# A change to a kernel

A Trainium2 kernel in raw Bass. Each change is traced through the code before it is run; then its result is given, and at the end why.

## The inputs

From the reference program:

~~~python
kernel_name = 'mk_xattn_seq_d2_seqx_r2_5af85a'
~~~

The reference program's inputs, by name, type and shape:

~~~text
x: float32 [16, 256, 512]
ctx_1024: float32 [16, 256, 512]
L0_xattn_ln1_g: float32 [512]
L0_xattn_ln1_b: float32 [512]
L0_xattn_ln2_g: float32 [512]
L0_xattn_ln2_b: float32 [512]
L0_xattn_ln3_g: float32 [512]
L0_xattn_ln3_b: float32 [512]
L0_xattn_a1_wq: float32 [512, 512]
L0_xattn_a1_wk: float32 [512, 512]
L0_xattn_a1_wv: float32 [512, 512]
L0_xattn_a1_wo: float32 [512, 512]
L0_xattn_a1_bo: float32 [512]
L0_xattn_a2_wq: float32 [512, 512]
L0_xattn_a2_wk: float32 [512, 512]
L0_xattn_a2_wv: float32 [512, 512]
L0_xattn_a2_wo: float32 [512, 512]
L0_xattn_a2_bo: float32 [512]
L0_xattn_ff_w1: float32 [512, 4096]
L0_xattn_ff_b1: float32 [4096]
L0_xattn_ff_w2: float32 [2048, 512]
L0_xattn_ff_b2: float32 [512]
L0_xattn_d_q1: float32 [1]
L0_xattn_d_k1: float32 [1]
L0_xattn_d_v1: float32 [1]
L0_xattn_d_w1: float32 [1]
L0_xattn_d_q2: float32 [1]
L0_xattn_d_k2: float32 [1]
L0_xattn_d_v2: float32 [1]
L0_xattn_d_w2: float32 [1]
L1_xattn_ln1_w: float32 [512]
L1_xattn_ln1_b: float32 [512]
L1_xattn_ln2_w: float32 [512]
L1_xattn_ln2_b: float32 [512]
L1_xattn_Wq: float32 [512, 512]
L1_xattn_bq: float32 [512]
L1_xattn_Wk: float32 [512, 512]
L1_xattn_bk: float32 [512]
L1_xattn_Wv: float32 [512, 512]
L1_xattn_bv: float32 [512]
~~~

## The kernel

This version passes the check below. Parts that the changes do not touch are left out, as marked.

~~~python
from contextlib import ExitStack
import concourse.bass as bass
from concourse import mybir
P = 128
ALU = mybir.AluOpType
ACT = mybir.ActivationFunctionType
F32 = mybir.dt.float32
BF16 = mybir.dt.bfloat16
F32R = mybir.dt.float32r
AX_X = mybir.AxisListType.X
B, TOK, D = 16, 256, 512
TT = TOK // P
KC = D // P
H0, DH0 = 16, 32
H1, DH1 = 8, 64
FF = 2048
FC = FF // P
GROUPS = H0 // 2
EPS = 1e-5
SCALE0 = DH0 ** -0.5
SCALE1 = DH1 ** -0.5
ROUND = 12582912.0
QMIN, QMAX, WMAX = -128.0, 127.0, 255.0
NAMES = ["x", "ctx_1024"] + ["L0_xattn_" + n for n in (
# ... lines 25 to 28 left out
def build(nc, t, out):
    ctx = ExitStack()
    def sb(stack, name, shape, dt=F32):
        return stack.enter_context(nc.sbuf_tensor(name, shape, dt))
    def ps(stack, name, shape, dt=F32):
        return stack.enter_context(nc.psum_tensor(name, shape, dt))
    def sem(name):
        return ctx.enter_context(nc.semaphore(name))
    with ctx:
# ... lines 38 to 40 left out
        mid = nc.dram_tensor("mid_dram", (B, P, TT, D), F32).ap()
# ... lines 42 to 70 left out
        def load_consts(sp):
            def load(dst, src):
                sp.dma_start(dst, src).then_inc(consts_loaded, 16)
                n_consts[0] += 16
            for n, dst in cols.items():
                load(dst[:], t[n])
            load(ff_b1[:], t["ff_b1"])
            for n, dst in rows.items():
                load(dst[:], t[n].partition_broadcast(P))
            for i, n in enumerate(("d_q1", "d_k1", "d_v1", "d_w1", "d_q2", "d_k2", "d_v2", "d_w2")):
                load(deltas[:, i:i + 1], t[n].partition_broadcast(P))
        N_CONSTS = 16 * (len(cols) + 1 + 4 + 8)
        def w_view(w):
            return w.rearrange("(k p) n -> p k n", p=P)
        def ln_sems(tag):
            return {k: sem(f"{tag}_{k}") for k in ("bn_stats_done", "moments_done", "vare_done", "rstd_done",
                                                   "xhat_done")}
        def ln_stats(dve, s, src, n):
            for j in range(TT):
                nc.vector.bn_stats(bn[:, j, :], src[:, j, :]).then_inc(s["bn_stats_done"], 1)
            dve.wait_ge(s["bn_stats_done"], TT * (n + 1))
            nc.vector.memset(spacer[:], 0.0)
            for j in range(TT):
                nc.vector.bn_aggr(mv[:, j, :], bn[:, j, :]).then_inc(s["moments_done"], 1)
        def ln_rstd(pool, s, n):
            pool.wait_ge(s["moments_done"], TT * (n + 1))
            nc.gpsimd.tensor_tensor(vare[:], mv[:, :, 1], eps[:], ALU.add).then_inc(s["vare_done"], 1)
            pool.wait_ge(s["vare_done"], n + 1)
            nc.gpsimd.tensor_tensor(rstd[:], vare[:], neghalf[:], ALU.pow).then_inc(s["rstd_done"], 1)
        def ln_xhat(dve, s, src, dst, n):
            dve.wait_ge(s["rstd_done"], n + 1)
            for j in range(TT):
                nc.vector.tensor_scalar(dst[:, j, :], src[:, j, :], mv[:, j, 0:1], rstd[:, j:j + 1],
                                        ALU.subtract, ALU.mult).then_inc(s["xhat_done"], 1)
        def transpose_chunks(bank, src, j):
            for c in range(2):
                for tt in range(TT):
                    k = 2 * j + c
                    last = nc.tensor.transpose(bank[:, c * TOK + tt * P:c * TOK + (tt + 1) * P],
                                               src[:, tt, k * P:(k + 1) * P], ident[:])
            return last
        def by_channel(bank, w, xT, j):
            for c in range(2):
                m = 2 * j + c
                for k in range(KC):
                    last = nc.tensor.matmul(bank[:, c * TOK:(c + 1) * TOK], w[:, k, m * P:(m + 1) * P], xT[:, k, :],
                                            start=(k == 0), stop=(k == KC - 1))
            return last
        def by_token(bank, w, xT, j):
            for k in range(KC):
                last = nc.tensor.matmul(bank[:], xT[:, k, j * P:(j + 1) * P], w[:, k, :],
                                        start=(k == 0), stop=(k == KC - 1))
            return last
        def split_matmul(acc, lhs, rhs, start, stop):
            for i, (l, r) in enumerate(((0, 0), (0, 1), (1, 0))):
                last = nc.tensor.matmul(acc, lhs(l), rhs(r), start=(start and i == 0), stop=(stop and i == 2))
            return last
        def by_channel_split(bank, w, xT, j):
            for c in range(2):
                m = 2 * j + c
                for k in range(KC):
                    last = split_matmul(bank[:, c * TOK:(c + 1) * TOK], lambda l: w[:, l, k, m * P:(m + 1) * P],
                                        lambda r: xT[:, r, k, :], k == 0, k == KC - 1)
            return last
        def by_token_split(bank, w, xT, j):
            for k in range(KC):
                last = split_matmul(bank[:], lambda l: xT[:, l, k, j * P:(j + 1) * P], lambda r: w[:, r, k, :],
                                    k == 0, k == KC - 1)
            return last
        def affine_act(dst, bank, j, g, b, done):
            for c in range(2):
                k = 2 * j + c
                last = nc.scalar.activation(dst[:, k, :], bank[:, c * TOK:(c + 1) * TOK], ACT.Identity,
                                            bias=b[:, k:k + 1], scale=g[:, k:k + 1])
            last.then_inc(done, 1)
        def affine_dve(dst, bank, j, g, b, done):
            for c in range(2):
                k = 2 * j + c
                last = nc.vector.tensor_scalar(dst[:, k, :], bank[:, c * TOK:(c + 1) * TOK], g[:, k:k + 1],
                                               b[:, k:k + 1], ALU.mult, ALU.add)
            last.then_inc(done, 1)
        PHASE2_FILLS = {0: [("q1", 0)], 1: [("q1", 1)], 2: [("k1", 0)], 3: [("k1", 1)], 4: [("o1", 0)],
                        5: [("o1", 1)], 6: [("v1", 0)], 7: [("ctxT", 0), ("ctxT", 1), ("v1", 1)]}
        PHASE1_FILLS = {0: [("h2T", 0), ("h2T", 1), ("k2", 0)], 1: [("q2", 0)], 2: [("q2", 1)], 3: [("k2", 1)],
                        4: [("o2", 0)], 5: [("o2", 1)], 6: [("v2", 0)], 7: [("hT", 0), ("hT", 1), ("v2", 1)]}
        def without(fills, *names):
            return {g: [f for f in fs if f[0] not in names] for g, fs in fills.items()}
        def listed(*phases):
            return [f for fills in phases for g in range(GROUPS) for f in fills.get(g, [])]
        def both(*names):
            return [(n, j) for n in names for j in range(2)]
        FIRST_FILLS = without(PHASE1_FILLS, "o2")
        ORDER = {
            "first": both("hT@0", "q1@0", "k1@0", "v1@0", "ctxT", "o1", "hT@1", "q1@1", "k1@1", "v1@1")
            + listed(FIRST_FILLS),
            "loop": listed(PHASE2_FILLS, PHASE1_FILLS),
            "peeled": listed(PHASE2_FILLS, without(PHASE1_FILLS, "hT")),
            "last": listed({4: [("o1", 0)], 5: [("o1", 1)], 7: both("ctxT")}) + both("o2")
            + listed(without(PHASE1_FILLS, "hT", "o2")) + both("o2@15"),
        }
        ROUNDS = B - 3
        def bank_of(stage, name, j):
            return 1 - j if name == "q2" else j
        def fills_of(stage, bank):
            return [f for f in ORDER[stage] if bank_of(stage, *f) == bank]
        def before(stage, b, name, j):
            bank = bank_of(stage, name, j)
            n = fills_of(stage, bank).index((name, j))
            if stage != "first":
                n += len(fills_of("first", bank))
                n += len(fills_of("loop", bank)) * (b if stage == "loop" else ROUNDS)
            if stage == "last":
                n += len(fills_of("peeled", bank))
            return n
        QUANTISED = ("q1", "k1", "v1", "q2", "k2", "v2")
        def kind_of(name):
            return name.split("@")[0]
        def quantised_before(stage, b, name, j):
            def those(s):
                return [f for f in ORDER[s] if kind_of(f[0]) in QUANTISED]
            n = those(stage).index((name, j))
            if stage != "first":
                n += len(those("first")) + len(those("loop")) * (b if stage == "loop" else ROUNDS)
            if stage == "last":
                n += len(those("peeled"))
            return n
        class Phase:
            def __init__(self, a, n, stage, b, fills, q_at, v_at, o_fill=None):
                self.a, self.n, self.stage, self.b, self.fills = a, n, stage, b, fills
                self.q_at, self.v_at, self.o_fill = q_at, v_at, o_fill
            def group(self, g):
                return GROUPS * self.n + g
            def steps(self, g):
                return self.fills.get(g, [])
        def at(stage, b, name, j):
            return (stage, b, name, j)
        def phase2(stage, b, n, fills, o_stage=None):
            if stage == "loop":
                base = 18 + 12 * b
            elif stage == "peeled":
                base = 18 + 12 * ROUNDS
            else:
                base = 18 + 12 * (ROUNDS + 1) + (6 if b == B - 1 else 0)
            return Phase(1, n, stage, b, fills, (base - 4, base - 2), base,
                         (stage, b, "o2" if isinstance(b, int) and b == B - 1 else "o1", 1))
        def phase1(stage, b, n, fills):
            base = 18 + 12 * (b if stage == "loop" else ROUNDS)
            return Phase(0, n, stage, b, fills, (base + 3, base + 4), base + 6, (stage, b, "o2", 1))
        TURNED = ("hT", "h2T", "ctxT")
        def turned_before(stage, b, name, j, kinds=TURNED):
            def those(s, fills=None):
                return [f[0] for f in (ORDER[s] if fills is None else fills)
                        if f[1] == 0 and kind_of(f[0]) in TURNED]
            n = 0
            if stage != "first":
                n += len(those("first")) + len(those("loop")) * (b if stage == "loop" else ROUNDS)
            if stage == "last":
                n += len(those("peeled"))
            here = those(stage, ORDER[stage][:ORDER[stage].index((name, j))])
            while here and kind_of(here[-1]) not in kinds:
                here.pop()
            return n + len(here)
        WEIGHTS = ("a1_wq", "a1_wk", "a1_wv", "a2_wk", "a2_wq", "a2_wv")
        W_CHUNKS = len(WEIGHTS) * KC
        STAGES = 2 * TT
        FIRST_CHUNKS = 3 * KC
        P_A = Phase(0, 0, "first", 0, {7: both("ctxT")}, (3, 4), 6)
        P_B = Phase(0, 1, "first", -1, FIRST_FILLS, (9, 10), 12, ("first", 0, "o1", 1))
        P_Y = phase2("last", B - 2, 30, {4: [("o1", 0)], 5: [("o1", 1)], 7: both("ctxT")})
        P_Z = phase2("last", B - 1, 31, {})
        def round_phases(stage, b):
            two_ = phase2(stage, b, 2 * b + 2, PHASE2_FILLS)
            fills = PHASE1_FILLS if stage == "loop" else without(PHASE1_FILLS, "hT")
            one_ = phase1(stage, b, 2 * b + 3, fills)
            if stage == "loop":
                prev = Phase(0, 2 * b + 1, "loop", b - 1, PHASE1_FILLS, None, 18 + 12 * b - 6, one_.o_fill)
            else:
                prev = phase1("loop", b - 1, 2 * b + 1, PHASE1_FILLS)
            return prev, two_, one_
        with ExitStack() as one:
            rows.update({n: sb(one, "r_" + n, [P, D]) for n in ("a1_bo", "a2_bo")})
            w1 = {n: sb(one, "w_" + n, [P, 2, KC, D], F32R) for n in WEIGHTS}
            wo = [sb(one, f"w_a{i + 1}_wo", [P, KC, D]) for i in range(2)]
            x_in = sb(one, "x_in", [P, TT, D])
            ctx_in = sb(one, "ctx_in", [P, TT, D])
            x_bo = sb(one, "x_bo", [P, TT, D])
            x1 = sb(one, "x1", [P, TT, D])
            x2 = sb(one, "x2", [P, TT, D])
            xhat = sb(one, "xhat", [P, TT, D])
            turned = sb(one, "turned", [P, KC, TOK])
            hT = sb(one, "hT", [P, 2, KC, TOK], F32R)
            ctxT = sb(one, "ctxT", [P, 2, KC, TOK], F32R)
            oT = sb(one, "oT", [P, KC, TOK])
            qT = [sb(one, f"qT{i}", [P, KC, TOK], BF16) for i in range(2)]
            kT = [sb(one, f"kT{i}", [P, KC, TOK], BF16) for i in range(2)]
            vQ = [sb(one, f"vQ{i}", [P, TT, D], BF16) for i in range(2)]
            shifted = sb(one, "shifted", [P, 2, D])
            e = sb(one, "e", [P, 2, 4, TOK])
            pq = sb(one, "pq", [P, 2, 4, TOK], BF16)
            pT = sb(one, "pT", [P, 2, 2, TT, TOK], BF16)
            negmax = sb(one, "negmax", [P, 2, 4])
            bias = sb(one, "bias", [P, 2, 4])
            sums = sb(one, "sums", [P, 2, 4])
            dsum = sb(one, "dsum", [P, 2, 4])
            rsum = sb(one, "rsum", [P, 2, 4])
            round_col = sb(one, "round_col", [P, 1])
            qk_scale4 = sb(one, "qk_scale4", [P, 2, 4])
            delta_w4 = sb(one, "delta_w4", [P, 2, 4])
            S = [ps(one, f"S{i}", [P, 2, 2, TOK]) for i in range(2)]
            T = ps(one, "T", [P, 2, TT, TOK], BF16)
            O = ps(one, "O", [P, 2, TOK])
            PJ = [ps(one, f"PJ{i}", [P, 512]) for i in range(2)]
            ln = ln_sems("ln")
            w_staged = [sem(f"w_staged{i}") for i in range(STAGES)]
            w_high_done = sem("w_high_done")
            w_low_done = sem("w_low_done")
            turned_high_done = sem("turned_high_done")
            turned_low_done = sem("turned_low_done")
            wo_loaded = [sem(f"wo_loaded{i}") for i in range(2)]
            x_loaded = sem("x_loaded")
            ctx_loaded = sem("ctx_loaded")
            x_bo_done = sem("x_bo_done")
            x1_bo_done = sem("x1_bo_done")
            x2_stored = sem("x2_stored")
            pj_filled = [sem(f"pj_filled{i}") for i in range(2)]
            pj_emptied = [sem(f"pj_emptied{i}") for i in range(2)]
            clipped = sem("clipped")
            quantised = sem("quantised")
            scores_done = sem("scores_done")
            max_done = sem("max_done")
            bias_done = sem("bias_done")
            exp_done = sem("exp_done")
            dsum_done = sem("dsum_done")
            rsum_done = sem("rsum_done")
            prob_scaled = sem("prob_scaled")
            prob_quantised = sem("prob_quantised")
            prob_transposed = sem("prob_transposed")
            pT_done = sem("pT_done")
            pv_done = sem("pv_done")
            oT_done = sem("oT_done")
            def stage_of(c):
                i = c % STAGES
                return (x1 if i < TT else x2)[:, i % TT, :]
            def act_weight_high(act, c):
                act.wait_ge(w_staged[c % STAGES], 16 * (c // STAGES + 1))
                nc.scalar.copy(w1[WEIGHTS[c // KC]][:, 0, c % KC, :], stage_of(c)).then_inc(w_high_done, 1)
            def dve_weight_low(dve, c):
                dve.wait_ge(w_high_done, c + 1)
                w = w1[WEIGHTS[c // KC]]
                nc.vector.tensor_tensor(w[:, 1, c % KC, :], stage_of(c), w[:, 0, c % KC, :],
                                        ALU.subtract).then_inc(w_low_done, 1)
            def chunks_beside(g):
                n = -(-(W_CHUNKS - FIRST_CHUNKS) // GROUPS)
                return range(FIRST_CHUNKS + n * g, min(FIRST_CHUNKS + n * (g + 1), W_CHUNKS))
            def wait_filled(eng, where):
                eng.wait_ge(pj_filled[bank_of(where[0], *where[2:])], before(*where) + 1)
            def wait_emptied(eng, where):
                eng.wait_ge(pj_emptied[bank_of(where[0], *where[2:])], before(*where) + 1)
            def ln_x1(b):
                return 2 * b + 2 if not (isinstance(b, int) and b == B - 1) else 2 * b + 1
            def ln_x(b):
                return 2 * b - 1
            def wait_weight(pe, name):
                pe.wait_ge(w_low_done, KC * (WEIGHTS.index(name) + 1))
            def pe_fill(pe, where):
# ... lines 336 to 339 left out
                if not (isinstance(n, int) and n == 0):
                    pe.wait_ge(pj_emptied[bank], n)
                if kind == "hT" or kind == "h2T":
                    seq = {"hT@0": 0, "hT@1": 1, "hT": b + 3, "h2T": b + 1}[name]
                    m = 0 if name == "hT@0" else (1 if name == "hT@1" else (ln_x(seq) if kind == "hT" else ln_x1(seq)))
                    pe.wait_ge(ln["xhat_done"], TT * (m + 1))
                    ins = transpose_chunks(PJ[bank], xhat, j)
                elif kind == "ctxT":
                    seq = 0 if stage == "first" else b + 1
                    pe.wait_ge(ctx_loaded, 16 * (seq + 1))
                    ins = transpose_chunks(PJ[bank], ctx_in, j)
                elif kind in ("o1", "o2"):
                    if stage == "first":
                        done = 1
                    elif name == "o2@15":
                        done = 32
                    elif stage == "last":
                        done = 30 if kind == "o1" else 31
                    else:
                        done = 2 * b + (2 if kind == "o1" else 3)
                    pe.wait_ge(oT_done, 2 * done)
                    if stage == "first":
                        pe.wait_ge(wo_loaded[0], 16)
                    ins = by_token(PJ[bank], wo[0 if kind == "o1" else 1], oT, j)
                else:
                    from_ctx = kind in ("k2", "v2")
                    pe.wait_ge(turned_low_done, 2 * turned_before(*where, ("ctxT",) if from_ctx else ("hT", "h2T")))
                    w = "a" + kind[1] + "_w" + kind[0]
                    if stage == "first":
                        wait_weight(pe, w)
                    ins = (by_token_split if kind[0] == "v" else by_channel_split)(
                        PJ[bank], w1[w], ctxT if from_ctx else hT, j)
                ins.then_inc(pj_filled[bank], 1)
            def pe_scores(pe, ph, g):
# ... lines 374 to 409 left out
            def pe_phase(pe, ph, prev, nxt):
                for g in range(GROUPS):
                    if g + 1 < GROUPS:
                        pe_scores(pe, ph, g + 1)
                    elif nxt:
                        pe_scores(pe, nxt, 0)
                    fills = ph.steps(g)
                    for name, j in fills:
                        if kind_of(name) in ("hT", "h2T", "ctxT"):
                            pe_fill(pe, at(ph.stage, ph.b, name, j))
                    if g >= 2:
# ... lines 421 to 427 left out
                    for name, j in fills:
                        if kind_of(name) not in ("hT", "h2T", "ctxT"):
                            pe_fill(pe, at(ph.stage, ph.b, name, j))
            def pe_drain(pe, ph):
                for g in range(3):
                    if g < 2:
                        pe_transpose_probs(pe, ph, g + GROUPS - 2)
                    pe_pv(pe, ph, g + GROUPS - 3)
            def act_shift(act, where):
                stage, b, name, j = where
                bank = bank_of(stage, name, j)
                wait_filled(act, where)
                n = quantised_before(*where)
                if not (isinstance(n, int) and n < 2):
                    act.wait_ge(quantised, n - 1)
                d = DELTA[kind_of(name)]
                nc.scalar.activation(shifted[:, bank, :], PJ[bank][:], ACT.Identity, bias=round_col[:, 0:1],
                                     scale=inv[:, d:d + 1]).then_inc(pj_emptied[bank], 1)
            def parts_of(where):
                return ctxT if kind_of(where[2]) == "ctxT" else hT
            def act_transposed(act, where):
                stage, b, name, j = where
                n = turned_before(*where)
                wait_filled(act, where)
                if not (isinstance(n, int) and n == 0):
                    act.wait_ge(turned_low_done, 2 * n)
                if kind_of(name) == "ctxT":
                    nc.scalar.copy(turned[:, 0:2, :], PJ[0][:].rearrange("p (c n) -> p c n", c=2)).then_inc(
                        pj_emptied[0], 1)
# ... lines 457 to 461 left out
            def act_exp(act, ph, g):
                n = ph.group(g)
                s = g % 2
                act.wait_ge(bias_done, n + 1)
                if not (isinstance(n, int) and n < 2):
                    act.wait_ge(prob_quantised, n - 1)
                for i in range(4):
                    nc.scalar.activation(e[:, s, i, :], S[s][:, i // 2, i % 2, :], ACT.Exp, bias=bias[:, s, i:i + 1],
                                         scale=qk_scale[:, ph.a:ph.a + 1],
                                         accum_out=sums[:, s, i:i + 1]).then_inc(exp_done, 1)
            def act_pT(act, ph, g):
                n = ph.group(g)
                act.wait_ge(prob_transposed, n + 1)
                if not (isinstance(n, int) and n < 2):
                    act.wait_ge(pv_done, n - 1)
                nc.scalar.copy(pT[:, g % 2], T[:]).then_inc(pT_done, 1)
            def act_oT(act, ph, half):
                act.wait_ge(pv_done, ph.group((half + 1) * GROUPS // 2))
                if half == 0 and ph.o_fill:
                    wait_filled(act, ph.o_fill)
                nc.scalar.activation(oT[:, 2 * half:2 * half + 2, :], O[:], ACT.Copy,
                                     scale=wv_scale[:, ph.a:ph.a + 1]).then_inc(oT_done, 1)
            def late(ph, prev, g):
                p, s = (ph, g - 1) if g else (prev, GROUPS - 1)
                if p is None:
                    return []
                return [at(p.stage, p.b, n, j) for n, j in p.steps(s) if kind_of(n) not in ("hT", "h2T", "ctxT")]
            def transposed(ph, g, j):
                return [at(ph.stage, ph.b, n, i) for n, i in ph.steps(g)
                        if kind_of(n) in ("hT", "h2T", "ctxT") and i == j]
            def act_phase(act, ph, prev):
                for g in range(GROUPS):
                    if ph is P_A:
                        for c in chunks_beside(g):
                            act_weight_high(act, c)
# ... lines 497 to 510 left out
            def act_drain(act, ph):
                for where in late(None, ph, 0):
                    act_shift(act, where)
                for g in range(2):
                    act_pT(act, ph, g + GROUPS - 2)
                act_oT(act, ph, 1)
# ... lines 517 to 526 left out
                nc.vector.tensor_scalar(dst, shifted[:, bank, :], ROUND, None, ALU.subtract).then_inc(quantised, 1)
            def dve_transposed(dve, where):
                stage, b, name, j = where
                n = turned_before(stage, b, name, 0)
                wait_filled(dve, where)
                if kind_of(name) == "ctxT":
                    nc.vector.tensor_copy(turned[:, 2:4, :], PJ[1][:].rearrange("p (c n) -> p c n", c=2)).then_inc(
                        pj_emptied[1], 1)
                else:
                    i = "2" if kind_of(name) == "h2T" else "1"
                    affine_dve(turned, PJ[1], 1, cols[f"ln{i}_g"], cols[f"ln{i}_b"], pj_emptied[1])
                wait_emptied(dve, where)
                parts = parts_of(where)
                nc.vector.tensor_copy(parts[:, 0, 2:4, :], turned[:, 2:4, :]).then_inc(turned_high_done, 1)
                dve.wait_ge(turned_high_done, 2 * (n + 1))
                nc.vector.tensor_tensor(parts[:, 1, 2:4, :], turned[:, 2:4, :], parts[:, 0, 2:4, :],
                                        ALU.subtract).then_inc(turned_low_done, 1)
            def dve_max(dve, ph, g):
                dve.wait_ge(scores_done, ph.group(g) + 1)
                nc.vector.tensor_reduce(negmax[:, g % 2, :], S[g % 2][:].rearrange("p i q n -> p (i q) n"), AX_X,
                                        ALU.max, negate=True).then_inc(max_done, 1)
            def dve_probs(dve, ph, g):
                n = ph.group(g)
                s = g % 2
                dve.wait_ge(dsum_done, n + 1)
                nc.vector.reciprocal(rsum[:, s, :], dsum[:, s, :]).then_inc(rsum_done, 1)
                dve.wait_ge(rsum_done, n + 1)
                for i in range(4):
                    nc.vector.tensor_scalar(e[:, s, i, :], e[:, s, i, :], rsum[:, s, i:i + 1], WMAX, ALU.mult,
                                            ALU.min).then_inc(prob_scaled, 1)
                dve.wait_ge(prob_scaled, 4 * (n + 1))
                if not (isinstance(n, int) and n < 2):
                    dve.wait_ge(prob_transposed, n - 1)
                nc.vector.tensor_scalar(pq[:, s], e[:, s], ROUND, ROUND, ALU.add,
                                        ALU.subtract).then_inc(prob_quantised, 1)
            def dve_residual(dve, where):
                stage, b, name, j = where
                seq = {"first": 0, "last": B - 1 if name in ("o1", "o2@15") else B - 2}.get(
                    stage, b + 1 if name == "o1" else b)
                wait_filled(dve, where)
                if name == "o1":
                    if j == 0:
                        dve.wait_ge(x_bo_done, seq + 1)
                        if stage != "first":
                            dve.wait_ge(x1_bo_done, seq)
                    src, dst = x_bo, x1
                else:
                    if j == 0:
                        dve.wait_ge(x1_bo_done, seq + 1)
                    src, dst = x2, x2
                nc.vector.tensor_tensor(dst[:, j, :], PJ[j][:], src[:, j, :], ALU.add).then_inc(pj_emptied[j], 1)
            def dve_ln_x1(dve, stage, b, m):
                for j in range(TT):
                    wait_emptied(dve, (stage, b, "o1", j))
                ln_stats(dve, ln, x1, m)
            def dve_phase(dve, ph, prev, nxt):
                for g in range(GROUPS):
                    if ph is P_A:
                        for c in chunks_beside(g):
                            dve_weight_low(dve, c)
                    if g + 1 < GROUPS:
                        dve_max(dve, ph, g + 1)
                    elif nxt:
                        dve_max(dve, nxt, 0)
                    for where in transposed(ph, g, 1):
                        dve_transposed(dve, where)
                    if g:
                        dve_probs(dve, ph, g - 1)
                    elif prev:
                        dve_probs(dve, prev, GROUPS - 1)
                    for where in late(ph, prev, g):
                        (dve_quantise if kind_of(where[2]) in QUANTISED else dve_residual)(dve, where)
                    if ("o1", 1) in ph.steps(5):
                        if g == 6:
                            dve_ln_x1(dve, ph.stage, ph.b, ln_x1(ph.b + 1))
                        if g == 7:
                            ln_xhat(dve, ln, x1, xhat, ln_x1(ph.b + 1))
                    if ("hT", 1) in ph.steps(7):
                        if g == 3:
                            dve.wait_ge(x_loaded, 16 * (ph.b + 4))
                            ln_stats(dve, ln, x_in, ln_x(ph.b + 3))
                        if g == 5:
                            ln_xhat(dve, ln, x_in, xhat, ln_x(ph.b + 3))
            def dve_drain(dve, ph):
                dve_probs(dve, ph, GROUPS - 1)
                for where in late(None, ph, 0):
                    dve_quantise(dve, where)
            def pool_bias(pool, ph, g):
                pool.wait_ge(max_done, ph.group(g) + 1)
                nc.gpsimd.tensor_tensor(bias[:, g % 2, :], negmax[:, g % 2, :], qk_scale4[:, ph.a, :],
                                        ALU.mult).then_inc(bias_done, 1)
            def pool_dsum(pool, ph, g):
                pool.wait_ge(exp_done, 4 * (ph.group(g) + 1))
                nc.gpsimd.tensor_tensor(dsum[:, g % 2, :], sums[:, g % 2, :], delta_w4[:, ph.a, :],
                                        ALU.mult).then_inc(dsum_done, 1)
            def pool_x_bo(pool, b):
                pool.wait_ge(x_loaded, 16 * (b + 1))
                for j in range(TT):
                    ins = nc.gpsimd.tensor_tensor(x_bo[:, j, :], x_in[:, j, :], rows["a1_bo"][:], ALU.add)
                ins.then_inc(x_bo_done, 1)
            def pool_x1_bo(pool, b):
                pool.wait_ge(x2_stored, 16 * b + 1)
                for j in range(TT):
                    ins = nc.gpsimd.tensor_tensor(x2[:, j, :], x1[:, j, :], rows["a2_bo"][:], ALU.add)
                ins.then_inc(x1_bo_done, 1)
            def pool_turned_low(pool, where):
                n = turned_before(*where)
                pool.wait_ge(turned_high_done, 2 * (n + 1))
                parts = parts_of(where)
                nc.gpsimd.tensor_tensor(parts[:, 1, 0:2, :], turned[:, 0:2, :], parts[:, 0, 0:2, :],
                                        ALU.subtract).then_inc(turned_low_done, 1)
            def pool_phase(pool, ph, nxt):
                for g in range(GROUPS):
                    if g + 1 < GROUPS:
                        pool_bias(pool, ph, g + 1)
                    elif nxt:
                        pool_bias(pool, nxt, 0)
                    for where in transposed(ph, g, 0):
                        pool_turned_low(pool, where)
                    if ph.a == 1 and g == 2 and ("o1", 1) in ph.steps(5):
                        pool_x1_bo(pool, ph.b)
                    pool_dsum(pool, ph, g)
                    if g == 6 and ("o1", 1) in ph.steps(5):
                        ln_rstd(pool, ln, ln_x1(ph.b + 1))
                        if ph.stage != "last":
                            for j in range(TT):
                                wait_emptied(pool, (ph.stage, ph.b, "o1", j))
                            pool_x_bo(pool, ph.b + 2)
                    if g == 3 and ("hT", 1) in ph.steps(7):
                        ln_rstd(pool, ln, ln_x(ph.b + 3))
            DELTA = {"q1": 0, "k1": 1, "v1": 2, "q2": 4, "k2": 5, "v2": 6}
            DEST = {"q1": qT[0], "k1": kT[0], "v1": vQ[0], "q2": qT[1], "k2": kT[1], "v2": vQ[1]}
            HEAVY0 = [("first", 0, n, j) for n in ("q1@0", "k1@0", "v1@0") for j in range(2)]
            HEAVY1 = [("first", 0, n, j) for n in ("q1@1", "k1@1", "v1@1") for j in range(2)]
            TAIL = [("last", B - 2, n, j) for g in range(GROUPS)
                    for n, j in without(PHASE1_FILLS, "hT", "o2").get(g, [])]
            with nc.Block() as block:
                @block.sync
                def _(sp):
                    sp.dma_start(x_in[:], x_v[0]).then_inc(x_loaded, 16)
                    load_consts(sp)
                    sp.dma_start(ctx_in[:], ctx_v[0]).then_inc(ctx_loaded, 16)
                    for c in range(W_CHUNKS):
                        if c >= STAGES:
                            sp.wait_ge(w_low_done, c - STAGES + 1)
                        k = c % KC
                        sp.dma_start(stage_of(c), t[WEIGHTS[c // KC]][k * P:(k + 1) * P, :]).then_inc(
                            w_staged[c % STAGES], 16)
                        if c == FIRST_CHUNKS:
                            sp.dma_start(wo[0][:], w_view(t["a1_wo"])).then_inc(wo_loaded[0], 16)
                    sp.dma_start(wo[1][:], w_view(t["a2_wo"])).then_inc(wo_loaded[1], 16)
                    sp.wait_ge(ln["xhat_done"], TT)
                    sp.wait_ge(x_bo_done, 1)
                    sp.dma_start(x_in[:], x_v[1]).then_inc(x_loaded, 16)
                    wait_filled(sp, ("first", 0, "ctxT", 1))
                    sp.dma_start(ctx_in[:], ctx_v[1]).then_inc(ctx_loaded, 16)
                    sp.wait_ge(ln["xhat_done"], 2 * TT)
                    sp.wait_ge(x_bo_done, 2)
                    sp.dma_start(x_in[:], x_v[2]).then_inc(x_loaded, 16)
                    def store(stage, b, name="o2"):
                        for j in range(TT):
                            wait_emptied(sp, (stage, b, name, j))
                        sp.dma_start(mid[B - 1 if name == "o2@15" else b], x2[:]).then_inc(x2_stored, 16)
                    with sp.Fori(0, ROUNDS) as b:
                        sp.wait_ge(x_bo_done, b + 3)
                        sp.dma_start(x_in[:], x_v[b + 3]).then_inc(x_loaded, 16)
                        wait_filled(sp, ("loop", b, "ctxT", 1))
                        sp.dma_start(ctx_in[:], ctx_v[b + 2]).then_inc(ctx_loaded, 16)
                        store("loop", b)
                    wait_filled(sp, ("peeled", ROUNDS, "ctxT", 1))
                    sp.dma_start(ctx_in[:], ctx_v[B - 1]).then_inc(ctx_loaded, 16)
                    store("peeled", ROUNDS)
                    store("last", B - 2)
                    store("last", B - 1, "o2@15")
                    sp.wait_ge(x2_stored, 16 * B + 1)
                @block.gpsimd
                def _(pool):
                    nc.gpsimd.memset(ident[:], 0.0).then_inc(ident_zeroed, 1)
                    pool.wait_ge(ident_zeroed, 1)
                    nc.gpsimd.affine_select(out=ident[:], in_=ident[:], compare_op=ALU.not_equal, fill=1.0, base=0,
                                            pattern=[[-1, P]], channel_multiplier=1).then_inc(ident_ready, 1)
                    nc.gpsimd.memset(neghalf[:], -0.5).then_inc(consts_set, 1)
                    nc.gpsimd.memset(credit[:], 0.0).then_inc(x2_stored, 1)
                    nc.gpsimd.memset(eps[:], EPS).then_inc(consts_set, 1)
                    pool.wait_ge(consts_set, 2)
                    ln_rstd(pool, ln, 0)
                    pool_turned_low(pool, ("first", 0, "hT@0", 0))
                    pool.wait_ge(consts_loaded, N_CONSTS)
                    pool_x_bo(pool, 0)
                    pool.wait_ge(scales_ready, 10)
                    pool_bias(pool, P_A, 0)
                    pool_phase(pool, P_A, None)
                    ln_rstd(pool, ln, 1)
                    for j in range(TT):
                        wait_emptied(pool, ("first", 0, "o1", j))
                    pool_x_bo(pool, 1)
                    pool_turned_low(pool, ("first", 0, "hT@1", 0))
                    ln_rstd(pool, ln, 2)
                    prev, two_, one_ = round_phases("loop", 0)
                    pool_bias(pool, P_B, 0)
                    pool_phase(pool, P_B, two_)
                    with pool.Fori(0, ROUNDS) as b:
                        prev, two_, one_ = round_phases("loop", b)
                        pool_phase(pool, two_, one_)
                        pool_phase(pool, one_, phase2("loop", b + 1, 2 * b + 4, {}))
                    prev, two_, one_ = round_phases("peeled", ROUNDS)
                    pool_phase(pool, two_, one_)
                    pool_phase(pool, one_, P_Y)
                    pool_phase(pool, P_Y, None)
                    pool_turned_low(pool, ("last", B - 2, "h2T", 0))
                    pool_x1_bo(pool, B - 1)
# ... lines 738 to 740 left out
                def _(dve):
# ... lines 742 to 762 left out
                    for a in range(2):
                        nc.vector.tensor_copy(qk_scale4[:, a, :], qk_scale[:, a:a + 1].to_broadcast([P, 4]))\
                            .then_inc(scales_ready, 1)
                    dve_transposed(dve, ("first", 0, "hT@0", 1))
                    for c in range(FIRST_CHUNKS):
                        dve_weight_low(dve, c)
                    for where in HEAVY0:
                        dve_quantise(dve, where)
                    dve_max(dve, P_A, 0)
                    dve_phase(dve, P_A, None, None)
                    dve.wait_ge(x_loaded, 32)
                    ln_stats(dve, ln, x_in, 1)
                    dve_probs(dve, P_A, GROUPS - 1)
                    ln_xhat(dve, ln, x_in, xhat, 1)
                    for j in range(TT):
                        dve_residual(dve, ("first", 0, "o1", j))
                    dve_transposed(dve, ("first", 0, "hT@1", 1))
                    dve_ln_x1(dve, "first", 0, 2)
                    for where in HEAVY1:
                        dve_quantise(dve, where)
# ... lines 783 to 786 left out
                    with dve.Fori(0, ROUNDS) as b:
                        prev, two_, one_ = round_phases("loop", b)
                        dve_phase(dve, two_, prev, one_)
                        dve_phase(dve, one_, two_, phase2("loop", b + 1, 2 * b + 4, {}))
                    prev, two_, one_ = round_phases("peeled", ROUNDS)
                    dve_phase(dve, two_, prev, one_)
                    dve_phase(dve, one_, two_, P_Y)
                    dve_phase(dve, P_Y, one_, None)
                    dve_drain(dve, P_Y)
                    for j in range(TT):
                        dve_residual(dve, ("last", B - 2, "o2", j))
                    for where in TAIL:
                        if kind_of(where[2]) in QUANTISED:
# ... lines 800 to 805 left out
                    for j in range(TT):
                        dve_residual(dve, ("last", B - 2, "o2@15", j))
                @block.scalar
                def _(act):
                    act.wait_ge(consts_loaded, N_CONSTS)
                    act.wait_ge(scales_ready, 10)
                    act_transposed(act, ("first", 0, "hT@0", 0))
                    for c in range(FIRST_CHUNKS):
                        act_weight_high(act, c)
                    for where in HEAVY0:
                        act_shift(act, where)
                    act_phase(act, P_A, None)
                    act_drain(act, P_A)
                    act_transposed(act, ("first", 0, "hT@1", 0))
                    for where in HEAVY1:
                        act_shift(act, where)
# ... lines 822 to 828 left out
                    act_phase(act, one_, two_)
                    act_phase(act, P_Y, one_)
                    act_drain(act, P_Y)
                    for where in TAIL:
                        if kind_of(where[2]) in QUANTISED:
# ... lines 834 to 839 left out
                def _(pe):
                    pe.wait_ge(ident_ready, 1)
                    pe.wait_ge(ident16_ready, 1)
                    for j in range(2):
                        pe_fill(pe, ("first", 0, "hT@0", j))
                    for where in HEAVY0:
                        pe_fill(pe, where)
                    pe_scores(pe, P_A, 0)
                    pe_phase(pe, P_A, None, None)
                    pe_drain(pe, P_A)
                    for name in ("o1", "hT@1"):
                        for j in range(2):
                            pe_fill(pe, ("first", 0, name, j))
                    for where in HEAVY1:
                        pe_fill(pe, where)
# ... lines 855 to 858 left out
                    with pe.Fori(0, ROUNDS) as b:
                        prev, two_, one_ = round_phases("loop", b)
                        pe_phase(pe, two_, prev, one_)
                        pe_phase(pe, one_, two_, phase2("loop", b + 1, 2 * b + 4, {}))
                    prev, two_, one_ = round_phases("peeled", ROUNDS)
                    pe_phase(pe, two_, prev, one_)
                    pe_phase(pe, one_, two_, P_Y)
                    pe_phase(pe, P_Y, one_, None)
                    pe_drain(pe, P_Y)
                    for j in range(2):
                        pe_fill(pe, ("last", B - 2, "o2", j))
                    for where in TAIL:
                        pe_fill(pe, where)
# ... lines 872 to 874 left out
                    for j in range(2):
                        pe_fill(pe, ("last", B - 2, "o2@15", j))
        HC = FC // 2
        with ExitStack() as both_halves:
            w2 = {n: sb(both_halves, "w_" + n, [P, KC, D]) for n in ("Wq", "Wk", "Wv")}
            part = nc.dram_tensor("part_dram", (B, P, TT, D), F32).ap()
            late_w_loaded = sem("late_w_loaded")
            for half in range(2):
              attends = half == 1
              tag = "AB"[half]
              with ExitStack() as two:
# ... lines 886 to 914 left out
                AG = [ps(two, f"AG{i}{tag}", [P, 512]) for i in range(2)]
                Y = [ps(two, f"Y{i}{tag}", [P, 512]) for i in range(2)]
                XT = [ps(two, f"XT{i}{tag}", [P, 512]) for i in range(2)]
# ... lines 918 to 951 left out
                STATS_AT, TURN_AT = (4, None) if attends else (3, 6)
                BASE_UNIT = 16 if attends else 1
                FILLS = (0, 1, 2, 3) + (("k", "v", "q") if attends else ())
                def fill2(b, name):
                    return len(FILLS) * b + FILLS.index(name)
                LNS = ("cT", "h3T'", "h4T") if attends else ("h3T'",)
                def ln_no(b, name, last=False):
                    if name == "h3T":
                        return 0
                    return 1 + len(LNS) * b + LNS.index(name) - (1 if last and name == "h4T" else 0)
                def pe_turn(pe, b, name, j, last=False):
                    n = ln_no(b, name, last)
                    pe.wait_ge(xt_emptied[j], n)
                    pe.wait_ge(ln4["xhat_done"], TT * (n + 1))
                    transpose_chunks(XT[j], xhatB if name in ("h3T", "h3T'") else xhatA, j).then_inc(xt_filled[j], 1)
                def pe_project(pe, b, name, j, last=False):
                    pe.wait_ge(ag_emptied[j], fill2(b, name))
                    for i in range(2):
                        pe.wait_ge(xt_emptied[i], ln_no(b, "h4T" if name == "q" else "cT", last) + 1)
                    if name == "v":
                        ins = by_token(AG[j], w2["Wv"], cT, j)
                    else:
                        ins = by_channel(AG[j], w2["W" + name], h4T if name == "q" else cT, j)
                    ins.then_inc(ag_filled[j], 1)
# ... lines 976 to 985 left out
                def pe_down(pe, b, f):
                    pe.wait_ge(mid_low_done, HC * b + f + 1)
                    if f == 0:
                        pe.wait_ge(x3_done, TT * b)
                    for tt in range(TT):
                        ins = split_matmul(Y[tt][:], lambda l: mid_parts[:, f % 2, l, tt * P:(tt + 1) * P],
                                           lambda r: down[:, f, r, :], f == 0, f == HC - 1)
                    ins.then_inc(down_done, 1)
# ... lines 994 to 1025 left out
                def q_ready(b):
                    return fill2(b, "q") + 1
# ... lines 1028 to 1062 left out
                def affine_of(name):
                    base_name, dst = {"c": ("p_ln2", lambda: cT), "h3": ("ln3", lambda: h3T),
                                      "h4": ("p_ln1", lambda: h4T)}[name.split("T")[0]]
                    g = cols[base_name + ("_w" if base_name[0] == "p" else "_g")]
                    return dst(), g, cols[base_name + "_b"]
                def act_weights_high(act, f):
                    act.wait_ge(up_staged[f % 2], 32 * (f // 2 + 1))
                    nc.scalar.copy(up[:, f, 0].rearrange("p k g n -> p g k n"), stage_up[:, f % 2]).then_inc(
                        w_high_done, 1)
                    act.wait_ge(down_staged[f % 2], 16 * (f // 2 + 1))
                    nc.scalar.copy(down[:, f, 0, :], stage_down[:, f % 2, :]).then_inc(w_high_done, 1)
# ... lines 1074 to 1093 left out
                def act_h3_high(act, b):
                    if isinstance(b, int) and b == 0:
                        act.wait_ge(xt_emptied[0], 1)
                    else:
                        act.wait_ge(xt_emptied[0], ln_no(b - 1, "h3T'") + 1)
                        act.wait_ge(ag_filled[1], fill2(b - 1, 3) + 1)
                    nc.scalar.copy(h3_parts[:, 0, 0:2, :], h3T[:, 0:2, :]).then_inc(h3_high_done, 1)
                def act_gate(act, b, f):
                    act.wait_ge(ag_filled[f % 2], fill2(b, f // 2) + 1)
                    if f >= 2:
                        act.wait_ge(mid_done, HC * b + f - 1)
                    c = FC + half * HC + f
                    nc.scalar.activation(gate[:, f % 2, :], AG[f % 2][:, TOK:2 * TOK], ACT.Gelu,
                                         bias=ff_b1[:, c:c + 1]).then_inc(gate_done, 1)
                def act_exp4(act, b, h):
                    act.wait_ge(max4_done, H1 * b + h + 1)
                    for qt in range(TT):
                        nc.scalar.activation(e4[:, h % 2, qt, :], S4[:, qt, :], ACT.Exp,
                                             bias=negmax4[:, h % 2, qt:qt + 1],
                                             accum_out=sums4[:, qt, h:h + 1]).then_inc(exp4_done, 1)
                def act_p4T(act, b, h):
                    act.wait_ge(probs4_transposed, H1 * b + h + 1)
                    if h >= 2:
                        act.wait_ge(pv4_done, H1 * b + h - 1)
                    nc.scalar.copy(p4T[:, h % 2], T4).then_inc(p4T_done, 1)
# ... lines 1119 to 1141 left out
                def dve_weights_low(dve, f):
                    dve.wait_ge(w_high_done, 2 * (f + 1))
                    nc.vector.tensor_tensor(up[:, f, 1].rearrange("p k g n -> p g k n"), stage_up[:, f % 2],
                                            up[:, f, 0].rearrange("p k g n -> p g k n"), ALU.subtract).then_inc(
                        w_low_done, 1)
                    nc.vector.tensor_tensor(down[:, f, 1, :], stage_down[:, f % 2, :], down[:, f, 0, :],
                                            ALU.subtract).then_inc(w_low_done, 1)
# ... lines 1149 to 1192 left out
                def dve_max4(dve, b, h):
                    dve.wait_ge(scores4_done, H1 * b + h + 1)
                    nc.vector.tensor_reduce(negmax4[:, h % 2, :], S4, AX_X, ALU.max, negate=True).then_inc(
                        max4_done, 1)
# ... lines 1197 to 1212 left out
                def dve_x3(dve, b):
                    dve.wait_ge(down_done, HC * (b + 1))
                    dve.wait_ge(base_ready, BASE_UNIT * (b + 1))
                    if attends:
                        dve.wait_ge(x3_bv_done, b)
                    else:
                        dve.wait_ge(stored, 16 * b + 1)
                    for j in range(TT):
                        nc.vector.tensor_tensor(x3[:, j, :], Y[j][:], base[:, j, :], ALU.add).then_inc(x3_done, 1)
# ... lines 1222 to 1260 left out
                def pool_base(pool, b):
                    pool.wait_ge(y_loaded, 16 * (b + 1))
                    pool.wait_ge(x3_done, TT * b)
                    for j in range(TT):
                        ins = nc.gpsimd.tensor_tensor(base[:, j, :], y_in[:, j, :], rows["ff_b2"][:], ALU.add)
                    ins.then_inc(base_ready, 1)
                def pool_h3_low(pool, b):
                    pool.wait_ge(h3_high_done, 2 * (b + 1))
                    nc.gpsimd.tensor_tensor(h3_parts[:, 1, 0:2, :], h3T[:, 0:2, :], h3_parts[:, 0, 0:2, :],
                                            ALU.subtract).then_inc(h3_low_done, 1)
                def pool_mid_low(pool, b, f):
                    pool.wait_ge(mid_high_done, HC * b + f + 1)
                    nc.gpsimd.tensor_tensor(mid_parts[:, f % 2, 1, :], mid_act[:, f % 2, :],
                                            mid_parts[:, f % 2, 0, :], ALU.subtract).then_inc(mid_low_done, 1)
# ... lines 1275 to 1297 left out
                        def load_y(b):
                            sp.dma_start(y_in[:], mid[b]).then_inc(y_loaded, 16)
                        def load_base(b):
                            sp.dma_start(base[:], part[b]).then_inc(base_ready, 16)
                        def load_kv(b):
                            sp.dma_start(kv_in[:], ctx_v[b]).then_inc(kv_loaded, 16)
                        def h3_normed(b):
                            return TT * (ln_no(b, "h3T'") + 1)
# ... lines 1306 to 1316 left out
                        def store(b, done):
                            if attends:
                                sp.wait_ge(res_done, done)
                                sp.dma_start(out_v[b], res).then_inc(stored, 16)
                            else:
                                sp.wait_ge(x3_done, done)
                                sp.dma_start(part[b], x3[:]).then_inc(stored, 16)
# ... lines 1324 to 1359 left out
                    def _(pool):
                        nc.gpsimd.memset(credit[:], 0.0).then_inc(stored, 1)
                        ln_rstd(pool, ln4, 0)
                        pool_h3_low(pool, 0)
                        pool_sequence2(pool, 0)
                        with pool.Fori(1, B - 1) as b:
                            pool_sequence2(pool, b)
                        pool_sequence2(pool, B - 1, last=True)
# ... lines 1368 to 1430 left out
def kernel(**inputs):
# ... lines 1432 to 1437 left out
    for name, a in layout(inputs).items():
        arrays[f"in_{name}_dram"] = a
        t[name] = nc.dram_tensor(f"in_{name}_dram", a.shape, _mybir.dt.from_np(a.dtype), kind="ExternalInput").ap()
    out = nc.dram_tensor("out_dram", (B, TOK, D), F32, kind="ExternalOutput").ap()
# ... lines 1442 to 1445 left out
~~~

## The check

Each version is built for the chip and then run in the instruction-level simulator with its race detector on. The run must end, and the outputs must be finite and agree with the reference within bounds. A version can fail by a data race, a semaphore race, a deadlock, NaN or inf, wrong values, a read of memory that it has not written, or a refusal by the build. The simulator fills memory that was never written with NaN and refuses most reads of bytes that still belong to an earlier tile.

## Change 1, to the kernel above

~~~diff
--- before.py
+++ after.py
@@ -149,10 +149,12 @@
                 last = nc.vector.tensor_scalar(dst[:, k, :], bank[:, c * TOK:(c + 1) * TOK], g[:, k:k + 1],
                                                b[:, k:k + 1], ALU.mult, ALU.add)
             last.then_inc(done, 1)
-        PHASE2_FILLS = {0: [("q1", 0)], 1: [("q1", 1)], 2: [("k1", 0)], 3: [("k1", 1)], 4: [("o1", 0)],
-                        5: [("o1", 1)], 6: [("v1", 0)], 7: [("ctxT", 0), ("ctxT", 1), ("v1", 1)]}
+        PHASE2_FILLS = {0: [("q1", 0)], 1: [("q1", 1)], 2: [("k1", 0)], 3: [("k1", 1)],
+                         4: [("o1", 0)], 5: [("ctxT", 0), ("ctxT", 1), ("o1", 1)], 6: [("v1", 0)], 7: [("v1", 1)]}
         PHASE1_FILLS = {0: [("h2T", 0), ("h2T", 1), ("k2", 0)], 1: [("q2", 0)], 2: [("q2", 1)], 3: [("k2", 1)],
-                        4: [("o2", 0)], 5: [("o2", 1)], 6: [("v2", 0)], 7: [("hT", 0), ("hT", 1), ("v2", 1)]}
+                         4: [("o2", 0)], 5: [("o2", 1)], 6: [("v2", 0)], 7: [("hT", 0), ("hT", 1), ("v2", 1)]}
+        CTX_AT, HT_AT = 5, 7
+        STATS_X_AT, XHAT_X_AT = 3, 5
         def without(fills, *names):
             return {g: [f for f in fs if f[0] not in names] for g, fs in fills.items()}
         def listed(*phases):
@@ -165,7 +167,7 @@
             + listed(FIRST_FILLS),
             "loop": listed(PHASE2_FILLS, PHASE1_FILLS),
             "peeled": listed(PHASE2_FILLS, without(PHASE1_FILLS, "hT")),
-            "last": listed({4: [("o1", 0)], 5: [("o1", 1)], 7: both("ctxT")}) + both("o2")
+            "last": listed(without(PHASE2_FILLS, "q1", "k1", "v1")) + both("o2")
             + listed(without(PHASE1_FILLS, "hT", "o2")) + both("o2@15"),
         }
         ROUNDS = B - 3
@@ -234,9 +236,9 @@
         W_CHUNKS = len(WEIGHTS) * KC
         STAGES = 2 * TT
         FIRST_CHUNKS = 3 * KC
-        P_A = Phase(0, 0, "first", 0, {7: both("ctxT")}, (3, 4), 6)
+        P_A = Phase(0, 0, "first", 0, {CTX_AT: both("ctxT")}, (3, 4), 6)
         P_B = Phase(0, 1, "first", -1, FIRST_FILLS, (9, 10), 12, ("first", 0, "o1", 1))
-        P_Y = phase2("last", B - 2, 30, {4: [("o1", 0)], 5: [("o1", 1)], 7: both("ctxT")})
+        P_Y = phase2("last", B - 2, 30, without(PHASE2_FILLS, "q1", "k1", "v1"))
         P_Z = phase2("last", B - 1, 31, {})
         def round_phases(stage, b):
             two_ = phase2(stage, b, 2 * b + 2, PHASE2_FILLS)
@@ -601,11 +603,11 @@
                             dve_ln_x1(dve, ph.stage, ph.b, ln_x1(ph.b + 1))
                         if g == 7:
                             ln_xhat(dve, ln, x1, xhat, ln_x1(ph.b + 1))
-                    if ("hT", 1) in ph.steps(7):
-                        if g == 3:
+                    if ("hT", 1) in ph.steps(HT_AT):
+                        if g == STATS_X_AT:
                             dve.wait_ge(x_loaded, 16 * (ph.b + 4))
                             ln_stats(dve, ln, x_in, ln_x(ph.b + 3))
-                        if g == 5:
+                        if g == XHAT_X_AT:
                             ln_xhat(dve, ln, x_in, xhat, ln_x(ph.b + 3))
             def dve_drain(dve, ph):
                 dve_probs(dve, ph, GROUPS - 1)
@@ -652,7 +654,7 @@
                             for j in range(TT):
                                 wait_emptied(pool, (ph.stage, ph.b, "o1", j))
                             pool_x_bo(pool, ph.b + 2)
-                    if g == 3 and ("hT", 1) in ph.steps(7):
+                    if g == STATS_X_AT and ("hT", 1) in ph.steps(HT_AT):
                         ln_rstd(pool, ln, ln_x(ph.b + 3))
             DELTA = {"q1": 0, "k1": 1, "v1": 2, "q2": 4, "k2": 5, "v2": 6}
             DEST = {"q1": qT[0], "k1": kT[0], "v1": vQ[0], "q2": qT[1], "k2": kT[1], "v2": vQ[1]}
~~~

### Trace

1. The diff, hunk by hunk.
- `PHASE2_FILLS`: `("ctxT", 0)` and `("ctxT", 1)` move from step 7 to the head of step 5, before `("o1", 1)`. This touches PJ[0], PJ[1], `pj_filled`, `pj_emptied`, `turned`, `ctxT`, `turned_high_done` and `turned_low_done`.
- `PHASE1_FILLS`: only whitespace.
- New constants `CTX_AT, HT_AT = 5, 7` and `STATS_X_AT, XHAT_X_AT = 3, 5`.
- `ORDER["last"]` and `P_Y` are rebuilt with `without(PHASE2_FILLS, "q1", "k1", "v1")`.
- `P_A` has its ctxT fills at step 5 instead of 7.
- `dve_phase` and `pool_phase`: literals 3, 5 and 7 become the named constants.

2. Constants. `STATS_X_AT` is 3, `XHAT_X_AT` is 5 and `HT_AT` is 7, equal to the replaced literals. They are defined in `build` and read in nested functions, so the names resolve. The LayerNorm hooks are unchanged.

3. Are `ORDER["last"]` and `P_Y` consistent? `without` gives {0..3: [], 4: [o1_0], 5: [ctxT_0, ctxT_1, o1_1], 6: [], 7: []}. Both uses take the same dictionary, and `pe_phase` issues turned kinds first within a step, which is the listed order. `before` therefore counts in the order in which PE fills each bank.

4. Is the previous content of `ctxT` still being read when it is overwritten at step 5? The readers on PE are k2 and v2, the last being v2_1 at step 7 of the preceding phase one. ACT's and DVE's writers begin with `wait_filled` on the ctxT fills, which PE issues later; Pool's begins with `turned_high_done`, which those two raise. The Trainium skill's TensorE page states that MATMULs complete in program order, so those reads are over. The next k2 and v2 wait on `turned_low_done` at the count from `turned_before`. The relative order h2T, hT, ctxT among turned fills does not change. No conflict is found here.

5. `P_A`, step 5. Bank 0 before ctxT_0 holds hT@0, q1@0, k1@0 and v1@0, hence 4 fills. v1@0 is emptied by `act_shift` in `HEAVY0`, before `act_phase`. DVE's `dve_transposed` for ctxT_1 needs PJ[1] filled 5 times, and its fourth fill is emptied by ACT too. `("o1", ...)` is not in P_A's fills. SP's order loads `ctx_in` once before the weights and reloads it after `wait_filled(... "ctxT", 1)`. P_A gets through on the printed lines.

6. Loop, b = 0, `two_`: the fill counts. Bank 0 of "first" has hT@0, q1@0, k1@0, v1@0, ctxT, o1, hT@1, q1@1, k1@1, v1@1 (10), then h2T_0, k2_0, q2_1 (`bank_of` returns 1 - j), v2_0, hT_0: 15 in all. Bank 1 likewise has 10 plus h2T_1, q2_0, k2_1, hT_1, v2_1: 15.
In the loop bank 0 continues q1_0 (16th), k1_0 (17th), o1_0 (18th), ctxT_0 (19th), v1_0. Bank 1 continues q1_1 (16th), k1_1 (17th), ctxT_1 (18th), o1_1 (19th), v1_1.

7. What does PE wait for at g = 5? It first issues scores for group 6. The loop over turned fills then reaches `pe_fill(ctxT, 0)`, which runs `pe.wait_ge(pj_emptied[bank], n)`. The lines computing `bank` and `n` are left out. The bank protocol allows a refill only once all earlier fills in it are emptied, and `before` gives 18 for ctxT_0. PE thus needs `pj_emptied[0]` at 18, which includes the emptying of o1_0. ctxT_1 stands behind it in the same PE stream.

8. Who empties o1_0, and when? `dve_residual` does, with `nc.vector.tensor_tensor(dst[:, j, :], PJ[j][:], ...).then_inc(pj_emptied[j], 1)`. `late(ph, prev, g)` takes `ph.steps(g - 1)`, so the o1_0 of step 4 is handled in DVE's g = 5 iteration. The body of `dve_phase` is printed whole, and its order at g = 5 is:
- `dve_max(dve, ph, 6)`
- `for where in transposed(ph, g, 1): dve_transposed(dve, where)`
- `dve_probs(dve, ph, 4)`
- `for where in late(ph, prev, g): ... dve_residual(dve, where)`

After the change `transposed(ph, 5, 1)` is no longer empty: it contains ctxT_1. Its wait is `wait_filled(dve, where)`, that is `pj_filled[1]` >= 18.

9. Does this close a cycle? DVE stops at `pj_filled[1]` >= 18. That value comes from PE's ctxT_1 fill, behind ctxT_0 on PE. ctxT_0 waits for `pj_emptied[0]` = 18, whose last increment is DVE's residual for o1_0, behind the stopped DVE wait. `pj_emptied[0]` stands at 17 (k1_0, emptied by ACT) and `pj_filled[1]` at 17. Each stream executes its waits in program order, so neither side can pass the other.

10. Could something else supply the missing count? ACT increments `pj_emptied[0]` in `act_shift` for quantised fills and in `act_transposed` for turned ones. The next such increment on bank 0 is ctxT_0 itself, which follows its own fill. Part of `act_phase` is left out, but o1 is added to the residual only by DVE, and an extra increment there would break the counts in every version. Pool only waits through `wait_emptied`. SP increments neither semaphore.

11. Why did step 7 avoid this? The fill before ctxT_0 in bank 0 was v1_0, emptied by ACT's `act_shift`. That shift needs `quantised` only for fills two or more earlier, and DVE had handled those at g <= 4. At phase one's step 7 the predecessor is v2_0 and at step 0 it is v1_0, both quantised kinds. The new place is the only one whose bank-0 predecessor is a DVE residual from the step just before.

12. Does `max_done` or the score bank let DVE skip ahead? `dve_max` for group 6 comes before the stop and adds nothing to bank 0. The same cycle would stand in the peeled phase and `P_Y`, but the first loop trip never finishes.

13. Weighing. No data race or wrong count appears before this point on the printed lines: P_A and P_B get through with unchanged fill relations. In the first trip of `Fori`, phase n = 2, g = 5, PE and DVE wait on each other on every schedule. The forecast is a deadlock; one unseen piece is the exact expression for `n`, which the bank protocol fixes.

Verdict before the run: it deadlocks (chance of passing: 3 in 100).

### Result

The version deadlocked.

~~~text
DeadlockException: Deadlock detected!
simulate(): machine quiescent with 8 timeline(s) still parked — deadlock:
  Core 0: PE waits for ACT, ACT waits for PE.
  The program has branches, so an instruction said to be still to come may never run.
  Core 0: PE is stuck at I-10221 (FusedRegOps, just before kernel.py:109): pj_emptied0 (Sem129) is 17 and must be >= 18. ACT I-2409 (Activation, kernel.py:446) adds 1 on each pass of its loop, and ACT is stuck in that loop at I-10207; 28 more instructions would add to it.
  Core 0: ACT is stuck at I-10207 (FusedRegOps, just before kernel.py:457): pj_filled0 (Sem127) is 18 and must be >= 19. PE I-3972 (Matmult, kernel.py:126) adds 1 on each pass of its loop, and PE is stuck in that loop at I-10221; 28 more instructions would add to it.
  Core 0: SP is stuck at I-10171 (FusedRegOps, just before kernel.py:694): x_bo_done (Sem124) is 2 and must be >= 3. PL I-404 (TensorTensor, kernel.py:627) would add 1, but comes 14 instructions after I-365, where PL is stuck; 1 more instruction would add to it.
  Core 0: DVE is stuck at I-1216 (TensorCopy, kernel.py:535): pj_filled1 (Sem128) is 17 and must be >= 18. PE I-4025 (Matmult, kernel.py:126) adds 1 on each pass of its loop, and PE is stuck in that loop at I-10221; 28 more instructions would add to it.
  Core 0: PL is stuck at I-365 (TensorTensor, kernel.py:638): turned_high_done (Sem118) is 10 and must be >= 12. ACT I-2489 (TensorCopy, 
~~~

## Trying a fix

Step 9 found it: PE's `pj_emptied0` at 17 of 18 lacks DVE's o1_0 residual, while DVE at `pj_filled1` 17 of 18 waits in `dve_transposed`, ahead of that residual. The repair can order residuals first; moving ctxT back would undo the change.

~~~diff
--- before.py
+++ after.py
@@ -591,4 +591,7 @@
                     elif nxt:
                         dve_max(dve, nxt, 0)
+                    for where in late(ph, prev, g):
+                        if kind_of(where[2]) not in QUANTISED:
+                            dve_residual(dve, where)
                     for where in transposed(ph, g, 1):
                         dve_transposed(dve, where)
@@ -598,5 +601,6 @@
                         dve_probs(dve, prev, GROUPS - 1)
                     for where in late(ph, prev, g):
-                        (dve_quantise if kind_of(where[2]) in QUANTISED else dve_residual)(dve, where)
+                        if kind_of(where[2]) in QUANTISED:
+                            dve_quantise(dve, where)
                     if ("o1", 1) in ph.steps(5):
                         if g == 6:
~~~

`pj_filled0` already stands at 18, so the o1_0 residual can run and raise `pj_emptied0` to 18; PE then fills both ctxT banks. Fill order and counts stay the same. Residuals at g = 5 and 6 now precede `dve_probs`, but need only fills from PE's previous step. The left-out order of `act_phase` could still hide a second cycle, though ACT already reached the ctxT wait. A pass is likely. Chance of passing: 88 in 100.

The patched version passed the check.

The run confirms that hoisting the residual breaks the cycle; the patched version was not run on a chip. It keeps ctxT at step 5 and cures the fault. It is wider than needed: o2 residuals, and those at g = 6, also move ahead of `dve_probs`. The forecast's "need only fills from PE's previous step" is false: at `j == 0`, `dve_residual` here also waits on `x1_bo_done` and, for o1, on `x_bo_done` too.

## Why change 1 failed

The rule is in the code: `pe_fill` runs `pe.wait_ge(pj_emptied[bank], n)`, so a bank is refilled only when its earlier fills are emptied. In the passing kernel ctxT stood at step 7, after DVE had emptied o1_0 at g = 5 and o1_1 at g = 6.

A chip would hang as well: these are semaphore waits in program order, and the Trainium skill's page on debugging hangs lists unsatisfiable waits as a cause. Not run on a chip.

The trace in hindsight. Steps 8 and 9 decided it, and they hold. Pool's wait for 12 also fits, with five turned pairs before this one.

Step 7 rested on the left-out lines that set `n`, and step 10 on left-out parts of `act_phase`. The failing run bears out both: PE does demand the count of step 7, and nothing else supplied it. It also confirms step 5's finding that P_A gets through, since the run reached the loop. The patched version changed only the order inside `dve_phase` that step 8 lists, and passed.

To carry over. When a fill is moved to another step, find its predecessor in the same PSUM bank and check that the engine emptying that predecessor does so before, in its own program order, it waits on the moved fill or on anything the producer issues behind it.
